# A change to a kernel

A Trainium2 kernel in raw Bass. Each change is traced through the code before it is run; then its result is given, and at the end why.

## The inputs

From the reference program:

~~~python
kernel_name = 'mk_gnn_resnorm_d1_gnn_r16_466f2a'
~~~

The reference program's inputs, by name, type and shape:

~~~text
x: float32 [3125, 128]
src: int32 [100000]
dst: int32 [100000]
edge_type_5: int32 [100000]
L0_gnn_W_Q: float32 [5, 8, 128, 16]
L0_gnn_W_K: float32 [5, 8, 128, 16]
L0_gnn_W_V: float32 [5, 8, 128, 16]
L0_gnn_attn_bias: float32 [5, 8]
L0_gnn_out_proj_w: float32 [128, 128]
L0_gnn_out_proj_b: float32 [128]
L0_gnn_ln_gamma: float32 [128]
L0_gnn_ln_beta: float32 [128]
~~~

## The kernel

This version passes the check below. Parts that the changes do not touch are left out, as marked.

~~~python
import concourse.bass as bass
from concourse import mybir
from contextlib import ExitStack
N = 3125
E = 100000
R = 5
H = 8
D = 16
C = 128
NB = 25
NQ = 196
HQ = 98
NT = 4 * NQ
KEYS = N * R
DUP_ROW = KEYS + 128
ROWS = 16128
QW = C + H
AW = C + H
NEG = -1.0e9
FAR = -1.0e30
EPS = 1e-5
SPAN = 24
SLOTS = 64
LC = H + 1
LAG = 23
KR = 26
OR = 25
PF = 3
SEEK = 500
POOL = 11264
TURNS = (2, 5, 8, 11, 14)
NORMS = (5, 6, 7, 13, 14)
FETCH = 2
F32 = mybir.dt.float32
BF16 = mybir.dt.bfloat16
I32 = mybir.dt.int32
U32 = mybir.dt.uint32
ALU = mybir.AluOpType
ACT = mybir.ActivationFunctionType
AX = mybir.AxisListType
def first_quad(b):
    return max(8 * b - 2, 0)
def last_quad(b):
    return min(8 * b + 9, NQ - 1)
def last_block(q):
    return min((16 * q + 58) // 128, NB - 1)
class Own:
    def __init__(self, sems, inc, per):
        self.sems = sems
        self.inc = inc
        self.per = per
    def wait(self, eng, turn):
        n = len(self.sems)
        if n == 1:
            eng.wait_ge(self.sems[0], (turn + 1) * (self.inc * self.per))
        else:
            eng.wait_ge(self.sems[turn % n], (turn // n + 1) * self.inc * self.per)
    def wait_all(self, eng, times):
        for t in range(max(times - len(self.sems), 0), times):
            self.wait(eng, t)
    def end(self, ins, i):
        sem = self.sems[0] if len(self.sems) == 1 else self.sems[i % len(self.sems)]
        for one in ins if isinstance(ins, list) else [ins]:
            one.then_inc(sem, self.inc)
class Counted:
    def __init__(self, sem, per):
        self.sem = sem
        self.per = per
        self.values = []
    def wait(self, eng, turn):
        eng.wait_ge(self.sem, self.values[turn])
    def wait_all(self, eng, times):
        self.wait(eng, times - 1)
    def end(self, ins, i):
        for one in ins if isinstance(ins, list) else [ins]:
            one.then_inc(self.sem, 1)
class Queues:
    def __init__(self, nc, ctx, parent=None):
        self.nc = nc
        self.ctx = ctx
        self.parent = parent
        self.steps = dict(parent.steps) if parent else {}
        names = ("scalar", "vector", "gpsimd", "tensor")
        self.tick = parent.tick if parent else ctx.enter_context(nc.semaphore("tick"))
        self.counts = parent.counts if parent else {k: ctx.enter_context(nc.semaphore("n_" + k)) for k in names}
        self.count = {}
        self.lists = {"sync": [], "scalar": [], "vector": [], "gpsimd": [], "tensor": []}
    def step(self, eng, name, inc, rolled):
        if name in self.steps:
            return
        inc, n, per = (*inc, 1)[:3] if isinstance(inc, tuple) else (inc, 1, 1)
        if inc == 1 and not rolled:
            self.steps[name] = Counted(self.counts[eng], per)
        else:
            self.steps[name] = Own([self.ctx.enter_context(self.nc.semaphore(f"s_{name}_{k}")) for k in range(n)],
                                   inc, per)
    def loop(self, count, body, rolled):
        for eng, name, inc, _, _ in body:
            self.step(eng, name, inc, rolled)
        for key in self.lists:
            mine = [b for b in body if b[0] == key]
            if not mine:
                continue
            if rolled:
                self.lists[key].append((None, mine, count))
            else:
                for i in range(count):
                    for _, name, inc, after, emit in mine:
                        fixed = [a if len(a) == 3 else (a[0], i + a[1]) for a in after]
                        self.lists[key].append((i, name, fixed, lambda e, i=i, emit=emit: emit(e, i)))
    def once(self, eng, name, inc, after, emit):
        self.step(eng, name, inc, False)
        self.lists[eng].append((-1, name, after, lambda e: emit(e, 0)))
    def at(self, eng, name, inc, turn, after, emit):
        self.step(eng, name, inc, False)
        self.lists[eng].append((turn, name, after, emit))
    def number(self):
        self.count = dict(self.parent.count) if self.parent else dict.fromkeys(self.lists, 0)
        for key, entries in self.lists.items():
            for turn, name, *_ in entries:
                if turn is not None and isinstance(self.steps[name], Counted):
                    one = self.steps[name]
                    self.count[key] += one.per
                    assert turn in (-1, len(one.values)), (name, turn, len(one.values))
                    one.values.append(self.count[key])
    def turn(self, eng, mine, i, key):
        for _, name, _, after, emit in mine:
            for a in after:
                if len(a) == 3:
                    self.steps[a[0]].wait_all(eng, a[2])
                elif a[1] == 0 or not isinstance(i, int) or i + a[1] >= 0:
                    self.steps[a[0]].wait(eng, i + a[1])
            if key == "gpsimd":
                eng.sem_inc(self.tick, 1)
            self.steps[name].end(emit(eng, i), i)
# ... lines 136 to 150 left out
class Region:
    def __init__(self, ap):
        self.ap = ap
        self.off = 0
    def take(self, shape, dt=F32, parts=128):
        n = 1
        for k in shape:
            n *= k
        words = n if dt not in (BF16,) else (n + 1) // 2
        a = self.ap[0:parts, self.off:self.off + words]
        self.off += words
        if dt != F32:
            a = a.bitcast(dt)
        names = "abcde"[:len(shape)]
        if len(shape) > 1:
            a = a.rearrange(f"p ({' '.join(names)}) -> p {' '.join(names)}",
                            **{m: k for m, k in zip(names, shape)})
        return a
def build(nc, x, src, dst, typ, wqs, wk, wv, bias, wo, bo, gamma, beta, out):
    ctx = ExitStack()
    with ctx:
        def sb(name, shape, dt=F32):
            return ctx.enter_context(nc.sbuf_tensor(name, shape, dt))
        def ps(name, shape, dt=F32):
            return ctx.enter_context(nc.psum_tensor(name, shape, dt))
        KV = nc.dram_tensor("KVtab", [NB * 640, 2 * C], F32).ap()
        QT = nc.dram_tensor("Qtab", [NB * 640, QW], F32).ap()
        QF = nc.dram_tensor("Qfast", [NB * 640, C], F32).ap()
        MX = nc.dram_tensor("MXtab", [ROWS, H], F32).ap()
        ACC = nc.dram_tensor("ACCtab", [ROWS, AW], F32).ap()
        CT = nc.dram_tensor("Ctab", [NB * 640, 48], BF16).ap()
        LB = [nc.dram_tensor(f"Ltab{b}", [(last_quad(b) - first_quad(b) + 1) * 512, LC], F32).ap() for b in range(NB)]
        ring = sb("ring", [128, KR * 4 * 2 * C])
        pool = sb("pool", [128, POOL])
        wq = sb("wq", [128, R, C])
        xs = sb("xs", [128, NB, C])
        aggT = sb("aggT", [128, NB * 128 + 32])
        hb = sb("hb", [128, 10, C])
        keyf = sb("keyf", [128, NT])
        kvi = sb("kvi", [128, NT], U32)
        relk = sb("relk", [128, NT], BF16)
# ... lines 192 to 196 left out
        beb = sb("beb", [128, C])
        ident = sb("ident", [128, 128])
        identb = sb("identb", [128, 128], BF16)
        pid = sb("pid", [128, 1])
        nk = sb("nk", [128, R, NB])
        io32 = sb("io32", [128, 32], BF16)
        strel = sb("strel", [128, NB], U32)
        n0i = sb("n0i", [1, NQ], I32)
        kbi = sb("kbi", [1, NQ], I32)
        flag = sb("flag", [1, 1], I32)
        pp = [ps(f"pp{i}", [128, 512]) for i in range(8)]
        early = Region(pool[:, :])
        xT = early.take([NB * 128])
        W = early.take([2, R, C])
        stg = early.take([2, R, 2 * C])
        stq = early.take([2, R, QW])
        assert early.off <= POOL
        temp = Region(ring[:, :])
        natd = temp.take([2, 577], I32, HQ)
        nats = temp.take([2, 512], I32, HQ)
        natt = temp.take([2, 512], I32, HQ)
        fd = temp.take([2, 577], F32, HQ)
        fs = temp.take([2, 512], F32, HQ)
        ft = temp.take([2, 512], F32, HQ)
        junk = natd.bitcast(F32)[:, :, 0:576]
        far5 = temp.take([2, 2], I32, 100)
        far5f = temp.take([2, 2], F32, 100)
        cmp1 = temp.take([NB + 1, 200])
        woS = temp.take([C])
        rows = temp.take([NB, SEEK], I32)
        rowsf = rows.bitcast(F32)
        nf = temp.take([NB])
        cnt = temp.take([NB])
        qi = temp.take([NB], U32)
        cnt2 = temp.take([NB])
        stf = temp.take([NB])
        n0f = temp.take([NQ])
        t4 = temp.take([NQ, 4])
        viol = temp.take([4], F32, HQ)
        v196 = temp.take([NQ])
        lim6 = temp.take([NQ])
        v25 = temp.take([2, NB])
        tot = temp.take([8])
        ones = temp.take([1])
        base = temp.take([NB])
        q = Queues(nc, ctx)
        once, loop = q.once, q.loop
        once("gpsimd", "id0", 1, [], lambda e, i: e.memset(ident[:, :], 0.0))
        once("gpsimd", "id", 1, [("id0", None, 1)], lambda e, i: e.affine_select(
            out=ident[:, :], in_=ident[:, :], compare_op=ALU.not_equal, fill=1.0, base=0,
            pattern=[[-1, 128]], channel_multiplier=1))
        once("gpsimd", "pid", 1, [], lambda e, i: e.iota(
# ... lines 249 to 259 left out
        for b in range(NB):
            end = edge
            while end < NQ and last_block(end) == b:
                end += 1
            if end > edge:
                once("gpsimd", "lim6", 1, [], lambda e, i, a=edge, z=end, b=b: e.memset(
                    lim6[:, a:z], float(128 * (b + 1) - 26)))
            edge = end
        once("vector", "nz", 1, [], lambda e, i: e.memset(natd[:, :, :], N))
        once("vector", "nz", 1, [], lambda e, i: e.memset(nats[:, 1, :], 0))
        once("vector", "nz", 1, [], lambda e, i: e.memset(natt[:, 1, :], 0))
        once("vector", "xz", 1, [], lambda e, i: e.memset(xs[:, 24, :], 0.0))
        for c in range(2):
            once("sync", "far", 16, [], lambda e, i, c=c: e.dma_start(
                far5[:, c, :], dst[c * 50000:(c + 1) * 50000].rearrange("(r c) -> r c", c=SEEK)[:, 0:2]))
        once("sync", "nat", 16, [("nz", None, 3)], lambda e, i: e.dma_start(
            natd[0:98, 0, 0:512], dst[0:HQ * 512].rearrange("(r c) -> r c", c=512)))
        once("sync", "nat", 16, [("nz", None, 3)], lambda e, i: e.dma_start(
            natd[0:98, 0, 512:577], dst[512:512 + HQ * 512].rearrange("(r c) -> r c", c=512)[:, 0:65]))
        once("sync", "nat", 16, [("nz", None, 3)], lambda e, i: e.dma_start(
            natd[0:97, 1, 0:512], dst[HQ * 512:195 * 512].rearrange("(r c) -> r c", c=512)))
        once("sync", "nat", 16, [("nz", None, 3)], lambda e, i: e.dma_start(
            natd[0:96, 1, 512:577], dst[99 * 512:195 * 512].rearrange("(r c) -> r c", c=512)[:, 0:65]))
        once("sync", "nat", 16, [("nz", None, 3)], lambda e, i: e.dma_start(
            natd[96:97, 1, 512:577], dst[195 * 512:195 * 512 + 65].rearrange("(r c) -> r c", r=1)))
        once("sync", "nat", 16, [("nz", None, 3)], lambda e, i: e.dma_start(
            natd[97:98, 1, 0:160], dst[195 * 512:E].rearrange("(r c) -> r c", r=1)))
        for t, a in ((nats, src), (natt, typ)):
            once("sync", "nst", 16, [], lambda e, i, t=t, a=a: e.dma_start(
                t[0:98, 0, :], a[0:HQ * 512].rearrange("(r c) -> r c", c=512)))
            once("sync", "nst", 16, [("nz", None, 3)], lambda e, i, t=t, a=a: e.dma_start(
                t[0:97, 1, :], a[HQ * 512:195 * 512].rearrange("(r c) -> r c", c=512)))
            once("sync", "nst", 16, [("nz", None, 3)], lambda e, i, t=t, a=a: e.dma_start(
                t[97:98, 1, 0:160], a[195 * 512:E].rearrange("(r c) -> r c", r=1)))
        once("scalar", "xl", 16, [], lambda e, i: e.dma_start(
            xs[:, 0:24, :], x[0:3072, :].rearrange("(b p) c -> p b c", p=128)))
        once("scalar", "xl", 16, [("xz", None, 1)], lambda e, i: e.dma_start(xs[0:53, 24, :], x[3072:N, :]))
        for k, a in ((0, wk), (1, wv), (2, wqs)):
            for r in range(R):
                once("scalar", "wl" if k < 2 else "wlq", 16, [], lambda e, i, k=k, a=a, r=r: e.dma_start(
                    (wq if k == 2 else W[:, k, :, :])[:, r, :].rearrange("p (k d) -> p k d", d=D), a[r].rearrange("k h d -> h k d")))
        once("scalar", "wlo", 16, [], lambda e, i: e.dma_start(woS[:, :], wo))
        once("scalar", "wlo", 16, [], lambda e, i: e.dma_start(
            bb[:, :, :].rearrange("p r h -> p (r h)"),
            bias.rearrange("r h -> (r h)").partition_broadcast(128)))
        for dst_, a in ((bob, bo), (gab, gamma), (beb, beta)):
            once("scalar", "wlo", 16, [], lambda e, i, d=dst_, a=a: e.dma_start(d[:, :], a.partition_broadcast(128)))
        once("vector", "f5", 1, [("far", None, 2)], lambda e, i: e.tensor_copy(far5f[:, :, :], far5[:, :, :]))
        once("vector", "idb", 1, [("id", None, 1)], lambda e, i: e.tensor_copy(identb[:, :], ident[:, :]))
        for c in range(2):
            once("tensor", "f5b", 1, [("f5", None, 1), ("id", None, 1)], lambda e, i, c=c: e.matmul(
                pp[6][:, c * 100:(c + 1) * 100], far5f[:, c, 0:1].broadcast_to([100, 128]), ident[0:100, 0:100],
                start=True, stop=True))
        once("vector", "cmp", 1, [("f5b", None, 2)], lambda e, i: e.tensor_copy(cmp1[:, 0, :], pp[6][:, 0:200]))
        for b in range(NB):
            once("vector", "cnt", 1, [("cmp", None, 1), ("nf", None, 1)], lambda e, i, b=b: e.tensor_scalar(
                cmp1[:, 1 + b, :], cmp1[:, 0, :], nf[:, b:b + 1], None, ALU.is_lt, op1=ALU.add,
                accum_out=cnt[:, b:b + 1]))
        once("vector", "cnt1", 1, [("cnt", None, NB)], lambda e, i: e.tensor_scalar(
            cnt[:, :], cnt[:, :], -1.0, 0.0, ALU.add, ALU.max))
        once("vector", "qi", 1, [("cnt1", None, 1)], lambda e, i: e.tensor_copy(qi[:, :], cnt[:, :]))
        for b in range(NB):
            once("gpsimd", "rows", (16, 1), [("qi", None, 1)], lambda e, i, b=b: e.indirect_dma_start(
                rows[:, b, :], None, dst.rearrange("(r c) -> r c", c=SEEK),
                bass.IndirectOffsetOnAxis(qi[:, b:b + 1], 0)))
        once("vector", "fd", 1, [("nat", None, 6)], lambda e, i: e.tensor_copy(fd[:, :, :], natd[:, :, :]))
        once("vector", "fs", 1, [("nst", None, 6)], lambda e, i: e.tensor_copy(fs[:, :, :], nats[:, :, :]))
        once("vector", "ft", 1, [("nst", None, 6)], lambda e, i: e.tensor_copy(ft[:, :, :], natt[:, :, :]))
        once("vector", "fkv", 1, [("fs", None, 1), ("ft", None, 1)], lambda e, i: e.scalar_tensor_tensor(
            fs[:, :, :], fs[:, :, :], 5.0, ft[:, :, :], ALU.mult, ALU.add))
        once("vector", "fk", 1, [("fkv", None, 1), ("fd", None, 1)], lambda e, i: e.scalar_tensor_tensor(
            ft[:, :, :], fd[:, :, 0:512], 5.0, ft[:, :, :], ALU.mult, ALU.add))
        def turn(name, plane, need, before):
            for c in range(2):
                for j in range(4):
                    once("tensor", name, 1, [(need, None, 1), ("id", None, 1)] + before,
                         lambda e, i, c=c, j=j: e.transpose(
                             pp[6 + c][:, j * HQ:(j + 1) * HQ], plane[:, c, j:512:4], ident[0:HQ, 0:HQ]))
        def turned(c):
            return pp[6 + c][:, 0:4 * HQ].rearrange("p (j r) -> p r j", j=4)
        def place(t, c):
            return t[:, c * 4 * HQ:(c + 1) * 4 * HQ].rearrange("p (r j) -> p r j", j=4)
        def first_nodes():
            for c in range(2):
                once("tensor", "tn0", 1, [("fd", None, 1), ("id", None, 1)], lambda e, i, c=c: e.matmul(
                    pp[7][:, c * HQ:(c + 1) * HQ], fd[:, c, 0:1].broadcast_to([HQ, 128]), ident[0:HQ, 0:HQ],
                    start=True, stop=True))
        once("vector", "n0f", 1, [("tn0", None, 2)], lambda e, i: e.tensor_copy(n0f[:, :], pp[7][:, 0:NQ]))
        once("vector", "n0i", 1, [("n0f", None, 1)], lambda e, i: e.tensor_copy(n0i[:, :], n0f[0:1, :]))
        once("vector", "kbi", 1, [("n0f", None, 1)], lambda e, i: e.tensor_scalar(
            kbi[:, :], n0f[0:1, :], 5.0, None, ALU.mult))
        once("vector", "v1", 1, [("fd", None, 1)], lambda e, i: e.scalar_tensor_tensor(
            junk[:, :, :], fd[:, :, 1:577], 1.0, fd[:, :, 0:576], ALU.mult, ALU.is_lt, accum_out=viol[:, 0:1]))
# ... lines 353 to 372 left out
        once("vector", "relk", 1, [("pad", None, 1), ("t4", None, 1)], lambda e, i: e.tensor_tensor(
            relk[:, :], cmp1.rearrange("p a b -> p (a b)")[:, 0:NT], t4.rearrange("p a b -> p (a b)"), ALU.add))
        def violations():
            once("tensor", "vt", 1, [("v1", None, 1), ("v2", None, 1), ("v3r", None, 1), ("ones", None, 1),
                                     ("keyf", None, 2)],
                 lambda e, i: e.matmul(pp[7][0:1, 256:260], ones[0:HQ, :], viol[:, :], start=True, stop=True))
        once("vector", "tot", 1, [("vt", None, 1)], lambda e, i: e.tensor_copy(tot[0:1, 0:4], pp[7][0:1, 256:260]))
# ... lines 380 to 389 left out
        once("vector", "stf", 1, [("seek", None, NB), ("cnt1", None, 1)], lambda e, i: e.scalar_tensor_tensor(
            stf[:, :], cnt[:, :], float(SEEK), cnt2[:, :], ALU.mult, ALU.add))
        once("vector", "v4", 1, [("stf", None, 1), ("base", None, 1)], lambda e, i: e.tensor_tensor(
            v25[:, 0, :], stf[:, :], base[:, :], ALU.subtract))
# ... lines 394 to 402 left out
        once("vector", "totr", 1, [("v5r", None, 1), ("v6r", None, 1), ("tot1", None, 1)], lambda e, i: e.tensor_reduce(
            tot[0:1, 6:7], tot[0:1, 0:6], AX.X, ALU.add))
        once("vector", "flag", 1, [("totr", None, 1)], lambda e, i: e.tensor_scalar(
            flag[:, :], tot[0:1, 6:7], 0.0, None, ALU.is_gt))
        def lift(e, b, out_, w, r0, r1):
            return e.matmul(out_, xT[:, b * 128:(b + 1) * 128],
                            w[:, r0:r1, :].rearrange("p r c -> p (r c)"), start=True, stop=True)
        def parts(ap):
            return ap.rearrange("p (r c) -> p r c", c=C)
        def turn_x(b):
            at("tensor", "xt", 1, b, [("xl", None, 2), ("id", None, 1), ("xtc", b - 1)],
               lambda e: e.transpose(pp[5][:, 0:128], xs[:, b, :], ident[:, :]))
            at("scalar", "xtc", 1, b, [("xt", b)], lambda e: e.activation(
                xT[:, b * 128:(b + 1) * 128], pp[5][:, 0:128], ACT.Copy))
        at = q.at
        once("tensor", "wg", 1, [("id", None, 1)],
             lambda e, i: e.transpose(pp[5][:, 0:128], ident[:, :], ident[:, :]))
        q.lists["tensor"].insert(0, q.lists["tensor"].pop())
        first_nodes()
        turn_x(0)
        for b in range(NB):
            if b + 1 < NB:
                turn_x(b + 1)
            at("tensor", "pa", 1, b, [("xtc", b), ("wl", None, 10), ("pk0", b - 2)],
               lambda e, b=b: lift(e, b, pp[b % 2][:, :], W[:, 0, :, :], 0, 4))
            at("scalar", "pk0", 1, b, [("pa", b), ("tabk", b - 2)], lambda e, b=b: e.activation(
                stg[:, b % 2, 0:4, 0:C], parts(pp[b % 2][:, :]), ACT.Copy))
            at("tensor", "pb", 1, b, [("pk1", b - 2)], lambda e, b=b: lift(e, b, pp[2 + b % 2][:, :], W[:, 1, :, :], 0, 4))
            at("scalar", "pk1", 1, b, [("pb", b), ("tabk", b - 2)], lambda e, b=b: e.activation(
                stg[:, b % 2, 0:4, C:2 * C], parts(pp[2 + b % 2][:, :]), ACT.Copy))
            at("tensor", "pc", 1, b, [("pk2", b - 1)], lambda e, b=b: [
                lift(e, b, pp[4][:, 0:C], W[:, 0, :, :], 4, 5), lift(e, b, pp[4][:, C:2 * C], W[:, 1, :, :], 4, 5)][1])
            at("scalar", "pk2", 1, b, [("pc", b), ("tabk", b - 2)], lambda e, b=b: e.activation(
                stg[:, b % 2, 4, :], pp[4][:, 0:2 * C], ACT.Copy))
            at("sync", "tabk", (16, 2), b, [("pk0", b), ("pk1", b), ("pk2", b)], lambda e, b=b: e.dma_start(
                KV[b * 640:(b + 1) * 640, :].rearrange("(p r) c -> p (r c)", r=R),
                stg[:, b % 2, :, :].rearrange("p r c -> p (r c)")))
            if b == TURNS[0]:
                turn("tn", fd, "fd", [("cmp", None, 1), ("n0f", None, 1)])
            elif b == TURNS[1]:
                turn("tv", fs, "fkv", [("reln", None, 2)])
            elif b == TURNS[2]:
                turn("tk", ft, "fk", [("kvi", None, 2)])
            elif b == TURNS[3]:
                violations()
            elif b == TURNS[4]:
                once("tensor", "pfree", 1, [("wlo", None, 5), ("tot", None, 1)],
                     lambda e, i: e.transpose(pp[7][:, 0:128], woS[:, :], ident[:, :]))
        once("vector", "woT", 1, [("pfree", None, 1)], lambda e, i: e.tensor_copy(woT[:, :], pp[7][:, 0:128]))
        slow = Queues(nc, ctx, q)
        for s in range(2):
            slow.once("vector", "stb", 1, [("wlo", None, 5)],
                      lambda e, i, s=s: e.tensor_copy(stq[:, s, :, C:QW], bb[:, :, :]))
        slow.loop(NB, [
            ("tensor", "pd", 1, [("wlq", None, 5), ("pk0", None, NB), ("pk1", None, NB), ("pk2", None, NB), ("pq0", -2)],
             lambda e, b: lift(e, b, pp[b % 2][:, :], wq, 0, 4)),
            ("scalar", "pq0", 1, [("pd", 0), ("tabq", -2)], lambda e, b: e.activation(
                stq[:, b % 2, 0:4, 0:C], parts(pp[b % 2][:, :]), ACT.Copy, scale=0.25)),
            ("tensor", "pe", 1, [("pq1", -2)], lambda e, b: lift(e, b, pp[2 + b % 2][:, 0:C], wq, 4, 5)),
            ("vector", "pq1", 1, [("pe", 0), ("tabq", -2)], lambda e, b: e.tensor_scalar(
                stq[:, b % 2, 4, 0:C], pp[2 + b % 2][:, 0:C], 0.25, None, ALU.mult)),
            ("sync", "tabq", (16, 2), [("pq0", 0), ("pq1", 0), ("stb", None, 2)], lambda e, b: e.dma_start(
                QT[b * 640:(b + 1) * 640, :].rearrange("(p r) c -> p (r c)", r=R),
                stq[:, b % 2, :, :].rearrange("p r c -> p (r c)"))),
# ... lines 467 to 474 left out
        def run(key, e):
# ... lines 476 to 486 left out
            with e.Else():
                quick.emit(key, e)
                if key == "sync":
                    for name, n in quick.ends:
                        quick.steps[name].wait_all(e, n)
            if key == "sync":
                q.steps["tabk"].wait_all(e, NB)
        @block.sync
        def _(e):
            run("sync", e)
        @block.scalar
        def _(e):
            run("scalar", e)
        @block.vector
        def _(e):
            run("vector", e)
        @block.gpsimd
        def _(e):
            run("gpsimd", e)
        @block.tensor
        def _(e):
            run("tensor", e)
def general(q, pp, v):
    once, loop = q.once, q.loop
    KV, QT, MX, ACC = v["KV"], v["QT"], v["MX"], v["ACC"]
    keyf, kvi, ident, pid, aggT = (v[k] for k in ("keyf", "kvi", "ident", "pid", "aggT"))
    room = Region(v["ring"][:, :])
    def sb(name, shape, dt=F32):
        return room.take(shape[1:], dt)
# ... lines 516 to 533 left out
    L = sb("g_L", [128, NT * H])
# ... lines 535 to 542 left out
    X = sb("g_X", [128, H, 128])
    mx = sb("g_mx", [128, H])
    ex = sb("g_ex", [128, H])
    EV = sb("g_EV", [128, AW])
    up = sb("g_up", [128, AW])
    KR, LB0, LB1, TT = pp[0][:, 0:128], pp[1], pp[2], pp[3][:, 0:AW]
    at = bass.ds
    def gather(buf, tab, idx):
        return lambda e, i: e.indirect_dma_start(buf[:, :], None, tab, bass.IndirectOffsetOnAxis(idx[:, 0:1], 0))
    def scatter(buf, tab, idx):
        return lambda e, i: e.indirect_dma_start(tab, bass.IndirectOffsetOnAxis(idx[:, 0:1], 0), buf[:, :], None)
    def row_of(col):
        return lambda e, i: e.matmul(KR, col[:, 0:1].broadcast_to([128, 128]), ident[:, :], start=True, stop=True)
    def spread(e, i):
        for h in range(H):
            last = e.matmul((LB0, LB1)[h // 4][:, (h % 4) * 128:(h % 4 + 1) * 128],
                            lg[:, h:h + 1].broadcast_to([128, 128]), ident[:, :], start=True, stop=True)
        return last
# ... lines 561 to 666 left out
def finish(q, pp, v):
    loop = q.loop
    xs, aggT, woT, bob, gab, beb, out = (v[k] for k in ("xs", "aggT", "woT", "bob", "gab", "beb", "out"))
# ... lines 670 to 676 left out
    q.once("vector", "feps", 1, [], lambda e, i: e.memset(epst[:, :], EPS))
    def stats(p, src, before):
        return [
            ("vector", f"{p}bs", 1, before, lambda e, b: e.bn_stats(st[:, b % 2, :], src(b))),
            ("vector", f"{p}ba", 1, [(f"{p}bs", 0)], lambda e, b: e.bn_aggr(mv[:, b % 2, :], st[:, b % 2, :])),
            ("scalar", f"{p}sq", 1, [(f"{p}ba", 0), ("feps", None, 1)], lambda e, b: e.activation(
                sd[:, b % 2:b % 2 + 1], mv[:, b % 2, 1:2], ACT.Sqrt, bias=epst[:, 0:1])),
            ("vector", f"{p}rc", 1, [(f"{p}sq", 0)], lambda e, b: e.reciprocal(
                sd[:, b % 2:b % 2 + 1], sd[:, b % 2:b % 2 + 1])),
            ("vector", f"{p}nm", 1, [(f"{p}rc", 0)], lambda e, b: e.tensor_scalar(
                src(b), src(b), mv[:, b % 2, 0:1], sd[:, b % 2:b % 2 + 1], ALU.subtract, ALU.mult)),
        ]
# ... lines 689 to 705 left out
def fast(q, pp, v):
    q.ends = []
    at = q.at
    ring, xs, aggT, hb, keyf, kvi, relk, reln = (
        v[k] for k in ("ring", "xs", "aggT", "hb", "keyf", "kvi", "relk", "reln"))
    woT, bb, bob, gab, beb, identb, nk, io32, strel, n0i, kbi = (
        v[k] for k in ("woT", "bb", "bob", "gab", "beb", "identb", "nk", "io32", "strel", "n0i", "kbi"))
    wq, ident = v["wq"], v["ident"]
    pid, KV, QF, CT, LB, out = (v[k] for k in ("pid", "KV", "QF", "CT", "LB", "out"))
# ... lines 715 to 719 left out
    X = room.take([2, H, SLOTS])
# ... lines 721 to 729 left out
    LR = sb("LR", [128, KR, 4, LC])
# ... lines 731 to 747 left out
    at("vector", "npid", 1, 0, [("pid", None, 1)], lambda e: e.tensor_scalar(
        npid[:, :], pid[:, :], -1.0, None, ALU.mult))
    at("vector", "one", 1, 0, [], lambda e: e.memset(one[:, :], 1.0))
    at("vector", "onesr", 1, 0, [], lambda e: e.memset(onesr[:, :], 1.0))
# ... lines 752 to 754 left out
    def values(e, key, table, what, k):
        if k % 8 == 0 or (key, what) not in regs:
            base = k - k % 8
            n = min(8, NQ - base)
            if (key, what) not in regs:
                regs[key, what] = [e.alloc_register(f"{what}{m}") for m in range(8)]
            e.load(regs[key, what][:n], table[0:1, base:base + n])
        top = (N - 1) * (5 if table is kbi else 1)
        return e.snap(regs[key, what][k % 8], min_val=0, max_val=top)
    def gathers(k):
        def emit(e):
            return [e.indirect_dma_start(
                kv[:, k % KR, j, :], None, KV, bass.IndirectOffsetOnAxis(kvi[:, 4 * k + j:4 * k + j + 1], 0))
                for j in range(4)]
        at("gpsimd", "kv", (16, 6, 4), k, [("tabk", None, NB), ("woT", None, 1), ("av", k - KR), ("prod", k - KR), ("kv", k - 6)]
           , emit)
    def spread(k):
        def emit(e):
            for j in range(4):
                last = e.matmul(pp[0][:, j * C:(j + 1) * C],
                                relk[:, 4 * k + j:4 * k + j + 1].broadcast_to([128, 128]), identb[:, :],
                                start=True, stop=True)
            return last
        at("tensor", "bc", 1, k, [("relk", None, 1), ("idb", None, 1), ("pk0", None, NB), ("abs", k - 1)], emit)
        at("scalar", "abs", 1, k, [("bc", k), ("npid", 0), ("oh2", k - 2), ("tabk", None, NB)],
           lambda e: e.activation(ab[:, k % 2, :], pp[0][:, :], ACT.Abs, bias=npid[:, 0:1]))
        at("scalar", "oh1", 1, k, [("abs", k), ("one", 0), ("qe", k - 2)],
           lambda e: e.activation(ohf[:, k % 2, :], ab[:, k % 2, :], ACT.Relu, bias=one[:, 0:1], scale=-1.0))
        at("scalar", "oh2", 1, k, [("abs", k), ("ce", k - OR)],
           lambda e: e.activation(ohr[:, k % OR, :], ab[:, k % 2, :], ACT.Relu, bias=one[:, 0:1], scale=-1.0))
    def load_q(k):
        at("sync", "qw", (16, 3), k, [("tq", None, last_block(k) + 1), ("kbi", None, 1), ("qe", k - 3)],
           lambda e: e.dma_start(qwin[:, k % 3, :], QF[bass.ds(values(e, "sync", kbi, "kq", k), 128), :]))
    def make_q(b, part):
        if part == 0:
            at("tensor", "xq", 1, b, [("pk1", None, NB), ("qd", b - 1)],
               lambda e: e.transpose(pp[1][:, 0:C], xs[:, b, :], ident[:, :]))
            at("scalar", "xqc", 1, b, [("xq", b), ("qc", b - 1), ("tabk", None, NB)],
               lambda e: e.activation(xqT[:, :], pp[1][:, 0:C], ACT.Copy))
        elif part == 1:
            at("tensor", "qa", 1, b, [("xqc", b), ("wlq", None, 5)], lambda e: e.matmul(
                pp[1][:, :], xqT[:, :], wq[:, 0:4, :].rearrange("p r c -> p (r c)"), start=True, stop=True))
            at("scalar", "qb", 1, b, [("qa", b), ("tq", b - 1)], lambda e: e.activation(
                stq[:, 0:4, :], pp[1][:, :].rearrange("p (r c) -> p r c", c=C), ACT.Copy, scale=0.25))
        else:
            at("tensor", "qc", 1, b, [("qb", b)], lambda e: e.matmul(
                pp[1][:, 0:C], xqT[:, :], wq[:, 4, :], start=True, stop=True))
            at("scalar", "qd", 1, b, [("qc", b), ("tq", b - 1)], lambda e: e.activation(
                stq[:, 4, :], pp[1][:, 0:C], ACT.Copy, scale=0.25))
            at("sync", "tq", (16, 2), b, [("qd", b)], lambda e: e.dma_start(
                QF[b * 640:(b + 1) * 640, :].rearrange("(p r) c -> p (r c)", r=R),
                stq[:, :, :].rearrange("p r c -> p (r c)")))
    def queries(k):
        def emit(e):
            for j in range(4):
                last = e.matmul(pp[2 + k % 2][:, j * C:(j + 1) * C], ohf[:, k % 2, j * C:(j + 1) * C],
                                qwin[:, k % 3, :], start=True, stop=True)
            return last
        at("tensor", "qe", 1, k, [("oh1", k), ("qw", k), ("prod", k - 2)], emit)
    def holders(k):
        return [b for b in range(NB) if first_quad(b) <= k <= last_quad(b)]
    written = {}
    def logits(k, part):
        used = [(f"lb{b}", None, last_quad(b) - first_quad(b) + 1) for b in holders(k - KR)] if k >= KR else []
        if part == 0:
            at("vector", "prod", 1, k, [("qe", k), ("kv", k), ("red", k - 1)], lambda e: e.tensor_tensor(
                prod[:, :].rearrange("p (j c) -> p j c", j=4), pp[2 + k % 2][:, :].rearrange("p (j c) -> p j c", j=4),
                kv[:, k % KR, :, 0:C], ALU.mult))
        elif part == 1:
            at("vector", "red", 1, k, [("prod", k), ("ta", k - KR)] + used, lambda e: e.tensor_reduce(
                LR[:, k % KR, :, 0:H], prod[:, :].rearrange("p (j h d) -> p j h d", j=4, d=D), AX.X, ALU.add))
        elif part == 2:
            at("vector", "kc", 1, k, [("keyf", None, 2)] + used, lambda e: e.tensor_copy(
                LR[:, k % KR, :, H], keyf[:, 4 * k:4 * k + 4]))
        else:
            for b in holders(k):
                t = written.get(b, 0)
                written[b] = t + 1
                f = (k - first_quad(b)) * 512
                at("sync", f"lb{b}", 16, t, [("red", k), ("kc", k)], lambda e, b=b, f=f: e.dma_start(
                    LB[b][f:f + 512, :].rearrange("(p j) c -> p (j c)", j=4),
                    LR[:, k % KR, :, :].rearrange("p j c -> p (j c)")))
    def fetch(b):
        n = last_quad(b) - first_quad(b) + 1
        at("gpsimd", "sg", (16, 2), b, [(f"lb{b}", None, n), ("xa", R * b - 1)],
           lambda e: e.indirect_dma_start(lwin[:, :], None, LB[b], bass.IndirectOffsetOnAxis(strel[:, b:b + 1], 0)))
    def maxima(t, part):
        b, r = divmod(t, R)
        win = lwin.rearrange("p (j c) -> p c j", c=LC)
# ... lines 844 to 862 left out
    def exps(t):
        b, r = divmod(t, R)
        def emit(e):
            return [e.activation(X[:, t % 2, h, :], X[:, t % 2, h, :], ACT.Exp, bias=c16[:, r, h:h + 1],
                                 accum_out=sm[:, r, h:h + 1]) for h in range(H)]
        at("scalar", "ex", (1, 1, H), t, [("mu", t), ("ra", b - 1)], emit)
# ... lines 869 to 882 left out
    def load_c(k):
        n = last_block(k) + 1
        at("sync", "cl", (16, 3), k, [("cw", None, n), ("kbi", None, 1), ("ce", k - 3)],
           lambda e: e.dma_start(cwin[:, k % 3, :], CT[bass.ds(values(e, "sync", kbi, "kc", k), 128), :]))
    def bring(k):
        def emit(e):
            for j in range(4):
                for m in range(3):
                    last = e.matmul(pp[4 + k % 2][:, j * 16:(j + 1) * 16], ohr[:, k % OR, j * C:(j + 1) * C],
                                    cwin[:, k % 3, m * 16:(m + 1) * 16], start=(m == 0), stop=(m == 2))
            return last
        at("tensor", "ce", 1, k, [("oh2", k), ("cl", k), ("atn", k - 2)], emit)
    def consts_of(k, lo):
        return pp[4 + k % 2][:, 0:64].rearrange("p (j c) -> p j c", j=4)[:, :, lo:lo + H]
    def shift(k):
        at("vector", "ta", 1, k, [("ce", k), ("te", k - 2), ("red", k)], lambda e: e.tensor_tensor(
            tt[:, k % 2, :, :], LR[:, k % KR, :, 0:H], consts_of(k, 0), ALU.add))
        at("scalar", "te", 1, k, [("ta", k), ("atn", k - 2)], lambda e: e.activation(
            te[:, k % 2, :, :], tt[:, k % 2, :, :], ACT.Exp))
    def weigh(k, part):
        if part == 0:
            at("vector", "on", 1, k, [("reln", None, 2), ("io32", None, 1), ("ag", k - 2)], lambda e: e.tensor_tensor(
# ... lines 905 to 914 left out
    def collect(k):
        def emit(e):
            for j in range(4):
                last = e.matmul(pp[6 + k % 2][:, 0:32], av[:, k % 2, j * C:(j + 1) * C], ohn[:, k % 2, j, :],
                                start=(j == 0), stop=(j == 3))
            return last
        at("tensor", "ag", 1, k, [("av", k), ("on", k), ("aa", k - 2)]
           + [("h0", b) for b in range(NB) if last_quad(b) + 1 == k - 2], emit)
    def gather_in(k):
        def emit(e):
            to = aggT[:, bass.ds(values(e, "vector", n0i, "na", k), 32)]
            return e.tensor_tensor(to, to, pp[6 + k % 2][:, 0:32], ALU.add)
        at("vector", "aa", 1, k, [("ag", k), ("az", 0), ("aa", k - 1), ("n0i", None, 1)], emit)
    def project(b):
        P = pp[6 + (last_quad(b) + 1) % 2][:, 128:256]
        m = b % 10
        def emit(e):
            e.matmul(P, aggT[:, b * 128:(b + 1) * 128], woT[:, :], start=True, stop=False)
            return e.matmul(P, onesr[0:1, :], bob[0:1, :], start=False, stop=True)
        at("tensor", "fo", 1, b, [("aa", min(last_quad(b) + 1, NQ - 1)), ("woT", None, 1), ("h0", b - 1),
                                  ("onesr", 0)], emit)
        at("vector", "h0", 1, b, [("fo", b)] + ([("n2", b - 10), ("od", b // 5 - 2)] if b >= 10 else []),
           lambda e: e.tensor_tensor(hb[:, m, :], P, xs[:, b, :], ALU.add))
    def project_stats(b):
        m = b % 10
        at("vector", "b1", 1, b, [("h0", b)], lambda e: e.bn_stats(st[:, 0, :], hb[:, m, :]))
        at("vector", "b2", 1, b, [("b1", b)], lambda e: e.bn_aggr(mv[:, 0, m, :], st[:, 0, :]))
    def root(g, n):
        m = g % 2 * 5
        at("scalar", f"q{n}", 1, g, [(f"b{2 * n}", 5 * g + 4), ("eps", 0)], lambda e: e.activation(
            sd[:, n - 1, m:m + 5], mv[:, n - 1, m:m + 5, 1], ACT.Sqrt, bias=epst[:, 0:1]))
        at("vector", f"r{n}", 1, g, [(f"q{n}", g)], lambda e: e.reciprocal(sd[:, n - 1, m:m + 5], sd[:, n - 1, m:m + 5]))
    def norm1(b, part):
        g, m = b // 5, b % 10
        y = hb[:, m, :]
        if part == 0:
            at("vector", "n1", 1, b, [("r1", g)], lambda e: e.scalar_tensor_tensor(
                y, y, mv[:, 0, m, 0:1], gab[:, :], ALU.subtract, ALU.mult))
        elif part == 1:
            at("vector", "g1", 1, b, [("n1", b)], lambda e: e.scalar_tensor_tensor(
                y, y, sd[:, 0, m:m + 1], xs[:, b, :], ALU.mult, ALU.add))
        elif part == 2:
            at("vector", "g2", 1, b, [("g1", b)], lambda e: e.tensor_tensor(y, y, beb[:, :], ALU.add))
        elif part == 3:
            at("vector", "b3", 1, b, [("g2", b)], lambda e: e.bn_stats(st[:, 1, :], y))
        else:
            at("vector", "b4", 1, b, [("b3", b)], lambda e: e.bn_aggr(mv[:, 1, m, :], st[:, 1, :]))
    def norm2(g):
        for m in range(5):
            k = g % 2 * 5 + m
            at("vector", "n2", 1, 5 * g + m, [("r2", g)], lambda e, k=k: e.tensor_scalar(
                hb[:, k, :], hb[:, k, :], mv[:, 1, k, 0:1], sd[:, 1, k:k + 1], ALU.subtract, ALU.mult))
        k = g % 2 * 5
        if g < 4:
            at("sync", "od", 16, g, [("n2", 5 * g + 4)], lambda e: e.dma_start(
                out[640 * g:640 * (g + 1), :].rearrange("(b p) c -> p b c", p=128), hb[:, k:k + 5, :]))
        else:
            at("sync", "od", 16, 4, [("n2", 24)], lambda e: e.dma_start(
                out[2560:3072, :].rearrange("(b p) c -> p b c", p=128), hb[:, 0:4, :]))
            at("sync", "od", 16, 5, [("n2", 24)], lambda e: e.dma_start(out[3072:N, :], hb[0:53, 4, :]))
    for b in range(2):
        for part in range(3):
            make_q(b, part)
    for k in range(PF):
        gathers(k)
        load_q(k)
    spread(0)
    spread(1)
    queries(0)
    S = NQ + LAG + 22
    first, begin = {}, 0
    for t in range(R * NB):
        begin = max(begin, last_quad(t // R) + 2 + t % R)
        first[begin] = t
        begin += 2 if t % R == R - 1 else 1
    second = {s + 1: t for s, t in first.items()}
    whole = {s + 2: t // R for s, t in first.items() if t % R == R - 1}
    done = {max(last_quad(b) + LAG + 3, 8 * b + LAG + 12): b for b in range(NB)}
    last = {s: b // 5 for s, b in done.items() if b % 5 == 4}
    norms = {}
    for s, g in last.items():
        for m in range(5):
            norms[s + (NORMS if g < 4 else (3, 4, 5, 6, 7))[m]] = 5 * g + m
    after = {s + (NORMS[4] + 2 if g < 4 else 9): g for s, g in last.items()}
    for s in range(S):
        c = s - LAG
# ... lines 1001 to 1003 left out
        for b in range(NB):
            if min(last_quad(b) + FETCH, NQ - 1) == s + PF:
                fetch(b)
        if s + PF < NQ:
# ... lines 1008 to 1058 left out
        if s in done:
            project(done[s])
        if s - 1 in done:
            project_stats(done[s - 1])
        if s in whole:
            constants(whole[s])
        if s in after:
            root(after[s], 2)
            norm2(after[s])
    q.ends = [(f"lb{b}", last_quad(b) - first_quad(b) + 1) for b in range(NB)] + [("cw", NB), ("tq", NB), ("od", 6)]
_INS = ["x", "src", "dst", "edge_type_5", "L0_gnn_W_Q", "L0_gnn_W_K", "L0_gnn_W_V", "L0_gnn_attn_bias",
        "L0_gnn_out_proj_w", "L0_gnn_out_proj_b", "L0_gnn_ln_gamma", "L0_gnn_ln_beta"]
def kernel(**inputs):
    import numpy as np
    import concourse.bacc as bacc
    from concourse.bass_utils import run_bass_kernel_spmd
    nc = bacc.Bacc("TRN2", target_bir_lowering=False, num_devices=1)
    arrays, args = {}, []
    for name in _INS:
        a = np.ascontiguousarray(inputs[name])
        arrays["in_" + name] = a
        args.append(nc.dram_tensor("in_" + name, a.shape, mybir.dt.from_np(a.dtype), kind="ExternalInput").ap())
    args.append(nc.dram_tensor("out_0", (N, C), F32, kind="ExternalOutput").ap())
    build(nc, *args)
    r = run_bass_kernel_spmd(nc, [arrays], core_ids=[0])
    return r.results[0]["out_0"]
~~~

## The check

Each version is built for the chip and then run in the instruction-level simulator with its race detector on. The run must end, and the outputs must be finite and agree with the reference within bounds. A version can fail by a data race, a semaphore race, a deadlock, NaN or inf, wrong values, a read of memory that it has not written, or a refusal by the build. The simulator fills memory that was never written with NaN and refuses most reads of bytes that still belong to an earlier tile.

## Change 1, to the kernel above

~~~diff
--- before.py
+++ after.py
@@ -26,9 +26,9 @@
 KR = 26
 OR = 25
 PF = 3
-SEEK = 500
+SEEK = 250
 POOL = 11264
-TURNS = (2, 5, 8, 11, 14)
+TURNS = (3, 6, 9, 13, 16, 18, 20)
 NORMS = (5, 6, 7, 13, 14)
 FETCH = 2
 F32 = mybir.dt.float32
@@ -210,6 +210,7 @@
         W = early.take([2, R, C])
         stg = early.take([2, R, 2 * C])
         stq = early.take([2, R, QW])
+        eqs = early.take([R, C])
         assert early.off <= POOL
         temp = Region(ring[:, :])
         natd = temp.take([2, 577], I32, HQ)
@@ -219,9 +220,9 @@
         fs = temp.take([2, 512], F32, HQ)
         ft = temp.take([2, 512], F32, HQ)
         junk = natd.bitcast(F32)[:, :, 0:576]
-        far5 = temp.take([2, 2], I32, 100)
-        far5f = temp.take([2, 2], F32, 100)
-        cmp1 = temp.take([NB + 1, 200])
+        far5 = temp.take([4, 2], I32, 100)
+        far5f = temp.take([4, 2], F32, 100)
+        cmp1 = temp.take([NB + 1, 400])
         woS = temp.take([C])
         rows = temp.take([NB, SEEK], I32)
         rowsf = rows.bitcast(F32)
@@ -269,9 +270,8 @@
         once("vector", "nz", 1, [], lambda e, i: e.memset(nats[:, 1, :], 0))
         once("vector", "nz", 1, [], lambda e, i: e.memset(natt[:, 1, :], 0))
         once("vector", "xz", 1, [], lambda e, i: e.memset(xs[:, 24, :], 0.0))
-        for c in range(2):
-            once("sync", "far", 16, [], lambda e, i, c=c: e.dma_start(
-                far5[:, c, :], dst[c * 50000:(c + 1) * 50000].rearrange("(r c) -> r c", c=SEEK)[:, 0:2]))
+        once("sync", "far", 16, [], lambda e, i: e.dma_start(
+            far5[:, :, :], dst.rearrange("(c r s) -> r c s", c=4, s=SEEK)[:, :, 0:2]))
         once("sync", "nat", 16, [("nz", None, 3)], lambda e, i: e.dma_start(
             natd[0:98, 0, 0:512], dst[0:HQ * 512].rearrange("(r c) -> r c", c=512)))
         once("sync", "nat", 16, [("nz", None, 3)], lambda e, i: e.dma_start(
@@ -295,22 +295,22 @@
             xs[:, 0:24, :], x[0:3072, :].rearrange("(b p) c -> p b c", p=128)))
         once("scalar", "xl", 16, [("xz", None, 1)], lambda e, i: e.dma_start(xs[0:53, 24, :], x[3072:N, :]))
         for k, a in ((0, wk), (1, wv), (2, wqs)):
-            for r in range(R):
-                once("scalar", "wl" if k < 2 else "wlq", 16, [], lambda e, i, k=k, a=a, r=r: e.dma_start(
-                    (wq if k == 2 else W[:, k, :, :])[:, r, :].rearrange("p (k d) -> p k d", d=D), a[r].rearrange("k h d -> h k d")))
+            once("scalar", "wl" if k < 2 else "wlq", 16, [], lambda e, i, k=k, a=a: e.dma_start(
+                (wq if k == 2 else W[:, k, :, :]).rearrange("p r (k d) -> p (r k) d", d=D),
+                a.rearrange("r k h d -> h (r k) d")))
         once("scalar", "wlo", 16, [], lambda e, i: e.dma_start(woS[:, :], wo))
         once("scalar", "wlo", 16, [], lambda e, i: e.dma_start(
             bb[:, :, :].rearrange("p r h -> p (r h)"),
             bias.rearrange("r h -> (r h)").partition_broadcast(128)))
         for dst_, a in ((bob, bo), (gab, gamma), (beb, beta)):
             once("scalar", "wlo", 16, [], lambda e, i, d=dst_, a=a: e.dma_start(d[:, :], a.partition_broadcast(128)))
-        once("vector", "f5", 1, [("far", None, 2)], lambda e, i: e.tensor_copy(far5f[:, :, :], far5[:, :, :]))
+        once("vector", "f5", 1, [("far", None, 1)], lambda e, i: e.tensor_copy(far5f[:, :, :], far5[:, :, :]))
         once("vector", "idb", 1, [("id", None, 1)], lambda e, i: e.tensor_copy(identb[:, :], ident[:, :]))
-        for c in range(2):
+        for c in range(4):
             once("tensor", "f5b", 1, [("f5", None, 1), ("id", None, 1)], lambda e, i, c=c: e.matmul(
                 pp[6][:, c * 100:(c + 1) * 100], far5f[:, c, 0:1].broadcast_to([100, 128]), ident[0:100, 0:100],
                 start=True, stop=True))
-        once("vector", "cmp", 1, [("f5b", None, 2)], lambda e, i: e.tensor_copy(cmp1[:, 0, :], pp[6][:, 0:200]))
+        once("vector", "cmp", 1, [("f5b", None, 4)], lambda e, i: e.tensor_copy(cmp1[:, 0, :], pp[6][:, 0:400]))
         for b in range(NB):
             once("vector", "cnt", 1, [("cmp", None, 1), ("nf", None, 1)], lambda e, i, b=b: e.tensor_scalar(
                 cmp1[:, 1 + b, :], cmp1[:, 0, :], nf[:, b:b + 1], None, ALU.is_lt, op1=ALU.add,
@@ -409,31 +409,47 @@
                             w[:, r0:r1, :].rearrange("p r c -> p (r c)"), start=True, stop=True)
         def parts(ap):
             return ap.rearrange("p (r c) -> p r c", c=C)
-        def turn_x(b):
-            at("tensor", "xt", 1, b, [("xl", None, 2), ("id", None, 1), ("xtc", b - 1)],
-               lambda e: e.transpose(pp[5][:, 0:128], xs[:, b, :], ident[:, :]))
-            at("scalar", "xtc", 1, b, [("xt", b)], lambda e: e.activation(
-                xT[:, b * 128:(b + 1) * 128], pp[5][:, 0:128], ACT.Copy))
         at = q.at
+        def turn_x(b, before):
+            P = pp[4 + b % 2][:, 256:384]
+            at("tensor", "xt", 1, b, [("xl", None, 2), ("id", None, 1), ("pk2", b - 4), ("xtc", b - 2)],
+               lambda e: e.transpose(P, xs[:, b, :], ident[:, :]))
+            return lambda: at("scalar", "xtc", 1, b, [("xt", b)] + before, lambda e: e.activation(
+                xT[:, b * 128:(b + 1) * 128], P, ACT.Copy))
+        def early_q(b):
+            P = pp[6]
+            at("tensor", "ea", 1, b, [("wlq", None, 1), ("keyf", None, 2), ("eb", b - 1)],
+               lambda e: lift(e, b, P[:, :], wq, 0, 4))
+            at("vector", "eq0", 1, b, [("ea", b), ("tp", b - 1)], lambda e: e.tensor_scalar(
+                eqs[:, 0:4, :], parts(P[:, :]), 0.25, None, ALU.mult))
+            at("tensor", "ec", 1, b, [("eq0", b)], lambda e: lift(e, b, P[:, 0:C], wq, 4, 5))
+            at("vector", "eb", 1, b, [("ec", b), ("tp", b - 1)], lambda e: e.tensor_scalar(
+                eqs[:, 4, :], P[:, 0:C], 0.25, None, ALU.mult))
+            at("sync", "tp", (16, 2), b, [("eb", b)], lambda e: e.dma_start(
+                QF[b * 640:(b + 1) * 640, :].rearrange("(p r) c -> p (r c)", r=R),
+                eqs.rearrange("p r c -> p (r c)")))
         once("tensor", "wg", 1, [("id", None, 1)],
              lambda e, i: e.transpose(pp[5][:, 0:128], ident[:, :], ident[:, :]))
         q.lists["tensor"].insert(0, q.lists["tensor"].pop())
         first_nodes()
-        turn_x(0)
+        turn_x(0, [])()
+        turn_x(1, [])()
         for b in range(NB):
-            if b + 1 < NB:
-                turn_x(b + 1)
-            at("tensor", "pa", 1, b, [("xtc", b), ("wl", None, 10), ("pk0", b - 2)],
+            at("tensor", "pa", 1, b, [("xtc", b), ("wl", None, 2), ("pk0", b - 2)],
                lambda e, b=b: lift(e, b, pp[b % 2][:, :], W[:, 0, :, :], 0, 4))
             at("scalar", "pk0", 1, b, [("pa", b), ("tabk", b - 2)], lambda e, b=b: e.activation(
                 stg[:, b % 2, 0:4, 0:C], parts(pp[b % 2][:, :]), ACT.Copy))
             at("tensor", "pb", 1, b, [("pk1", b - 2)], lambda e, b=b: lift(e, b, pp[2 + b % 2][:, :], W[:, 1, :, :], 0, 4))
             at("scalar", "pk1", 1, b, [("pb", b), ("tabk", b - 2)], lambda e, b=b: e.activation(
                 stg[:, b % 2, 0:4, C:2 * C], parts(pp[2 + b % 2][:, :]), ACT.Copy))
-            at("tensor", "pc", 1, b, [("pk2", b - 1)], lambda e, b=b: [
-                lift(e, b, pp[4][:, 0:C], W[:, 0, :, :], 4, 5), lift(e, b, pp[4][:, C:2 * C], W[:, 1, :, :], 4, 5)][1])
+            turned_x = turn_x(b + 2, [("pc", b)]) if b + 2 < NB else None
+            at("tensor", "pc", 1, b, [("pk2", b - 2), ("xtc", b)], lambda e, b=b: [
+                lift(e, b, pp[4 + b % 2][:, 0:C], W[:, 0, :, :], 4, 5),
+                lift(e, b, pp[4 + b % 2][:, C:2 * C], W[:, 1, :, :], 4, 5)][1])
             at("scalar", "pk2", 1, b, [("pc", b), ("tabk", b - 2)], lambda e, b=b: e.activation(
-                stg[:, b % 2, 4, :], pp[4][:, 0:2 * C], ACT.Copy))
+                stg[:, b % 2, 4, :], pp[4 + b % 2][:, 0:2 * C], ACT.Copy))
+            if turned_x:
+                turned_x()
             at("sync", "tabk", (16, 2), b, [("pk0", b), ("pk1", b), ("pk2", b)], lambda e, b=b: e.dma_start(
                 KV[b * 640:(b + 1) * 640, :].rearrange("(p r) c -> p (r c)", r=R),
                 stg[:, b % 2, :, :].rearrange("p r c -> p (r c)")))
@@ -445,6 +461,8 @@
                 turn("tk", ft, "fk", [("kvi", None, 2)])
             elif b == TURNS[3]:
                 violations()
+            elif b in TURNS[5:]:
+                early_q(TURNS.index(b) - 5)
             elif b == TURNS[4]:
                 once("tensor", "pfree", 1, [("wlo", None, 5), ("tot", None, 1)],
                      lambda e, i: e.transpose(pp[7][:, 0:128], woS[:, :], ident[:, :]))
@@ -454,7 +472,7 @@
             slow.once("vector", "stb", 1, [("wlo", None, 5)],
                       lambda e, i, s=s: e.tensor_copy(stq[:, s, :, C:QW], bb[:, :, :]))
         slow.loop(NB, [
-            ("tensor", "pd", 1, [("wlq", None, 5), ("pk0", None, NB), ("pk1", None, NB), ("pk2", None, NB), ("pq0", -2)],
+            ("tensor", "pd", 1, [("wlq", None, 1), ("pk0", None, NB), ("pk1", None, NB), ("pk2", None, NB), ("pq0", -2)],
              lambda e, b: lift(e, b, pp[b % 2][:, :], wq, 0, 4)),
             ("scalar", "pq0", 1, [("pd", 0), ("tabq", -2)], lambda e, b: e.activation(
                 stq[:, b % 2, 0:4, 0:C], parts(pp[b % 2][:, :]), ACT.Copy, scale=0.25)),
@@ -783,25 +801,26 @@
         at("scalar", "oh2", 1, k, [("abs", k), ("ce", k - OR)],
            lambda e: e.activation(ohr[:, k % OR, :], ab[:, k % 2, :], ACT.Relu, bias=one[:, 0:1], scale=-1.0))
     def load_q(k):
-        at("sync", "qw", (16, 3), k, [("tq", None, last_block(k) + 1), ("kbi", None, 1), ("qe", k - 3)],
+        at("sync", "qw", (16, 3), k, [("tp", None, 2), ("tq", max(last_block(k) - 2, -1)), ("kbi", None, 1), ("qe", k - 3)],
            lambda e: e.dma_start(qwin[:, k % 3, :], QF[bass.ds(values(e, "sync", kbi, "kq", k), 128), :]))
     def make_q(b, part):
+        n = b - 2
         if part == 0:
-            at("tensor", "xq", 1, b, [("pk1", None, NB), ("qd", b - 1)],
+            at("tensor", "xq", 1, n, [("pk1", None, NB), ("qd", n - 1)],
                lambda e: e.transpose(pp[1][:, 0:C], xs[:, b, :], ident[:, :]))
-            at("scalar", "xqc", 1, b, [("xq", b), ("qc", b - 1), ("tabk", None, NB)],
+            at("scalar", "xqc", 1, n, [("xq", n), ("qc", n - 1), ("tabk", None, NB)],
                lambda e: e.activation(xqT[:, :], pp[1][:, 0:C], ACT.Copy))
         elif part == 1:
-            at("tensor", "qa", 1, b, [("xqc", b), ("wlq", None, 5)], lambda e: e.matmul(
+            at("tensor", "qa", 1, n, [("xqc", n), ("wlq", None, 1)], lambda e: e.matmul(
                 pp[1][:, :], xqT[:, :], wq[:, 0:4, :].rearrange("p r c -> p (r c)"), start=True, stop=True))
-            at("scalar", "qb", 1, b, [("qa", b), ("tq", b - 1)], lambda e: e.activation(
+            at("scalar", "qb", 1, n, [("qa", n), ("tq", n - 1)], lambda e: e.activation(
                 stq[:, 0:4, :], pp[1][:, :].rearrange("p (r c) -> p r c", c=C), ACT.Copy, scale=0.25))
         else:
-            at("tensor", "qc", 1, b, [("qb", b)], lambda e: e.matmul(
+            at("tensor", "qc", 1, n, [("qb", n)], lambda e: e.matmul(
                 pp[1][:, 0:C], xqT[:, :], wq[:, 4, :], start=True, stop=True))
-            at("scalar", "qd", 1, b, [("qc", b), ("tq", b - 1)], lambda e: e.activation(
+            at("scalar", "qd", 1, n, [("qc", n), ("tq", n - 1)], lambda e: e.activation(
                 stq[:, 4, :], pp[1][:, 0:C], ACT.Copy, scale=0.25))
-            at("sync", "tq", (16, 2), b, [("qd", b)], lambda e: e.dma_start(
+            at("sync", "tq", (16, 2), n, [("qd", n)], lambda e: e.dma_start(
                 QF[b * 640:(b + 1) * 640, :].rearrange("(p r) c -> p (r c)", r=R),
                 stq[:, :, :].rearrange("p r c -> p (r c)")))
     def queries(k):
@@ -972,9 +991,6 @@
             at("sync", "od", 16, 4, [("n2", 24)], lambda e: e.dma_start(
                 out[2560:3072, :].rearrange("(b p) c -> p b c", p=128), hb[:, 0:4, :]))
             at("sync", "od", 16, 5, [("n2", 24)], lambda e: e.dma_start(out[3072:N, :], hb[0:53, 4, :]))
-    for b in range(2):
-        for part in range(3):
-            make_q(b, part)
     for k in range(PF):
         gathers(k)
         load_q(k)
@@ -1065,7 +1081,7 @@
         if s in after:
             root(after[s], 2)
             norm2(after[s])
-    q.ends = [(f"lb{b}", last_quad(b) - first_quad(b) + 1) for b in range(NB)] + [("cw", NB), ("tq", NB), ("od", 6)]
+    q.ends = [(f"lb{b}", last_quad(b) - first_quad(b) + 1) for b in range(NB)] + [("cw", NB), ("tq", NB - 2), ("tp", 2), ("od", 6)]
 _INS = ["x", "src", "dst", "edge_type_5", "L0_gnn_W_Q", "L0_gnn_W_K", "L0_gnn_W_V", "L0_gnn_attn_bias",
         "L0_gnn_out_proj_w", "L0_gnn_out_proj_b", "L0_gnn_ln_gamma", "L0_gnn_ln_beta"]
 def kernel(**inputs):
~~~

### Trace

**Step 1. The hunks, in order.**
- Constants: `SEEK` 500→250; `TURNS` goes from five to seven entries.
- Early region: `eqs` [5,128] is added in `pool`.
- Temp region in `ring`: `far5`, `far5f` and `cmp1` grow; `rows` shrinks through `SEEK`.
- `far`: one DMA instead of two.
- Weights: one DMA per tensor, so `wl` has 2 turns and `wlq` 1.
- `f5b`: four matmuls into pp[6]; `cmp` reads 400 columns.
- `turn_x`: banks 4 and 5, columns 256:384, two blocks ahead; `pc`/`pk2` alternate banks 4 and 5.
- `early_q`: bank 6, `ea`, `eq0`, `ec`, `eb`, `tp`; it writes QF blocks 0 and 1.
- `load_q` waits on `tp` and `tq`; `make_q` turns are shifted by two; the two initial `make_q` blocks are gone; `q.ends` is adjusted.

**Step 2. Space.** Early words: 3200 + 1280 + 2560 + 1360 + 640 = 9040, below 11264. In temp, `cmp1` adds 26·200 = 5200 words, `rows` saves 25·250 = 6250, and the far pair adds 8, so the total falls. The `pool` and `ring` allocations keep their sizes.

**Step 3. Boundary search.** E/250 = 400 rows. `"(c r s) -> r c s"` with c=4, s=250 gives r=100, and `[:, :, 0:2]` matches `far5` [100,4,2]. Four matmuls fill columns 0:400, 1600 bytes, inside one bank. `cmp` waits for four. The count sums 400 comparisons, and row order does not matter. After subtracting 1 and clamping, indices are 0..399, valid for the 400-row view. `stf` multiplies by `SEEK`. The `seek` lines are left out. `("far", None, 1)` matches the single DMA.

**Step 4. Weight loads.** The destination `p r (k d) -> p (r k) d` is [128,40,16]; r steps 128 = 8·16, so r and k merge. The source `r k h d -> h (r k) d` merges too, since r steps 8·128·16. Each of the 128 partitions takes 40 runs, about 320 descriptors per engine, far below 65,535. `wait_all(2)` on one semaphore asks 32, all of both DMAs. `wlq` asks 16. All printed waits were changed to 2 or 1.

**Step 5. Banks 4 and 5.** Tensor at b=0: pa, pb, xt(2) in bank 4, pc(0) in bank 4. xt(2) waits `xtc` 0, so the scalar read of bank 4 is over. `xtc`(2) waits `pc` 0, so no scalar read meets that matmul. At b=2: xt(4) waits `pk2` 0 and `xtc` 2; pc(2) waits the same. At b=22: xt(24) waits `pk2` 20 and `xtc` 22. At b=23 and 24 no transpose is made. `pc` with start=True clears bits and not the data in 256:384, and nothing accumulates there. Could scalar deadlock? `xtc`(b+2) follows `pk2`(b), which already needs pc(b), and pc(b) needs only older scalar work. No cycle.

**Step 6. `early_q`.** It runs at b=18 and b=20 with turns 0 and 1. `ea` waits `("keyf", None, 2)`, the last visible evacuation from the turns using bank 6. `eq0` reads before `ec` overwrites, and `ea`(1) waits `eb` 0. `eq0`(1) waits `tp` 0 before rewriting `eqs`. `tp` waits `eb`, whose vector count also covers `eq0`. Vector's earlier work needs tensor only up to `vt` at b=13; `woT` is queued after `eb`. Sync holding at `tp`(0) blocks tabk 19, but `ec` is already ahead of pa(19), so it clears. The [P,·] PSUM reads into SBUF are legal on VectorE.

**Step 7. QF reads.** `load_q` waits both `tp` turns. For last_block 1 the second wait is turn −1, and negative turns are already used in this code, such as `("xtc", b - 1)` at b=0. For last_block 2 it is turn 0, block 2. Does one `tq` turn cover the turn before, on the other semaphore? Yes: `qb`(n) waits `tq` n−1 before `tq` n is issued. Turns n = b−2 start at 0, as the `number` assertion needs, and `q.ends` has 23 + 2.

**Step 8. Waits lost with the two `make_q` blocks.** Tensor lost `pk1` NB before qe(0) writes pp[2]. qe(0) waits `oh1` 0, a later value of the same scalar counter, which closes it. Banks 4 and 5 close similarly through `oh2`. Bank 6 closes through `av`, a vector count after `eb`.

**Step 9. `qwin`.** Formerly the first `qw` DMA waited on `tq`, behind `xqc`'s `("tabk", None, NB)`. Now it waits only on `tp` and `kbi`. If `qwin` overlaid `stg`, no wait would order it after tabk 23 and 24. Its allocation is left out. Known candidates, `X` 1024, `ohr` 6400, `ohf` 1024, `ab` 512, `prod` 512, `xqT` 128, `stq` 640 and `av` 1024, could fill 11264 exactly if `ab` is bf16, which leaves `qwin` a separate tensor. That is suggestive, not proof.

**Step 10. `eqs` under the fast buffers.** `tp`(1) reads pool words 8400..9040. It is waited on only by sync in `load_q`. Scalar's abs/oh1/oh2 for k=0 and 1 wait `tabk` only, and the Trainium skill states that DMA completion is not FIFO per issuing engine. From k=2, bc(2) follows qe(0), which needs `qw` and so `tp`. So no wait on `tp` itself covers slots 0 and 1 of `ab`, `ohf` or `ohr`, should they lie on those words. The layout is left out, so neither printed line shows a collision.

**Step 11. Weighing.** Arithmetic, counts, banks and queue order close on printed lines. The riskiest new access is the `eqs` reuse of `pool`; for QF itself `("tp", None, 2)` closes the read. The remaining doubt is a data race that depends on unseen placement. The forecast is a pass, with a data race as the main alternative.

Verdict before the run: it passes the check (chance of passing: 64 in 100).

### Result

The version passed the check.

## Why change 1 passed

A near version deadlocked:

~~~text
DeadlockException: Deadlock detected!
simulate(): machine quiescent with 10 timeline(s) still parked — deadlock:
  The program has branches, so an instruction said to be still to come may never run.
  Core 0: PE is stuck at I-28254 (Matmult, kernel.py:814): s_wlq_0 (Sem110) is 16 and must be >= 80. Everything found on this core that adds to it has run; ACT I-5935 (DMACopy, kernel.py:298) is the last in program order.
  Core 0: PL is stuck at I-23857 (RegisterMove, just before kernel.py:859): s_lb0_0 (Sem174) is 48 and must be >= 160. SP I-463 (DMACopy, kernel.py:853) would add 16, but comes 2 instructions after I-460, where SP is stuck; 6 more instructions would add to it.
[cut]
~~~

From that version to this one:

~~~diff
--- before.py
+++ after.py
@@ -812,5 +812,5 @@
                lambda e: e.activation(xqT[:, :], pp[1][:, 0:C], ACT.Copy))
         elif part == 1:
-            at("tensor", "qa", 1, n, [("xqc", n), ("wlq", None, 5)], lambda e: e.matmul(
+            at("tensor", "qa", 1, n, [("xqc", n), ("wlq", None, 1)], lambda e: e.matmul(
                 pp[1][:, :], xqT[:, :], wq[:, 0:4, :].rearrange("p r c -> p (r c)"), start=True, stop=True))
             at("scalar", "qb", 1, n, [("qa", n), ("tq", n - 1)], lambda e: e.activation(
~~~

The merged weight load turns five `wlq` increments into one, so every wait on that name must shrink with it. Here `once("scalar", "wl" if k < 2 else "wlq", 16, ...)` now runs once for `k == 2` and leaves the semaphore at 16. `wait_all(eng, times)` on a one-semaphore `Own` waits for turn `times - 1`, which for `wl` and `wlq` is `times * 16`. The new `qa` line asks `("wlq", None, 1)`, so 16; `ea` and `pd` ask the same. `pa` asks `("wl", None, 2)`, 32, matching two DMAs.

The near version differs only in `("wlq", None, 5)` on `qa`. That asks 5 · 16 = 80, and the message says PE is stuck because `s_wlq_0` "is 16 and must be >= 80", with everything found that adds to it already run. The Pool wait follows, likely as a consequence: `fetch(0)` needs ten `lb0` stores, 160, and has three, 48, with SP itself stuck before the store that would add 16.

The rule comes from the code's `wait` arithmetic and is confirmed by the message. In the kernel before the change `("wlq", None, 5)` was right, because a loop over `R` issued five DMAs.

The trace in hindsight. Step 4 decided it: it recounted `wl` as 32 and `wlq` as 16 and found all printed waits changed, the very line the near version missed. Step 10 has two false steps of wording. "waited on only by sync in `load_q`": `q.ends` also holds `("tp", 2)`. "wait `tabk` only": `abs` also waits `bc` and `npid`, `oh1` waits `abs` and `one`, and `oh2` waits `abs` (their `qe` and `ce` turns are negative at k=0 and 1). Step 9 guesses at a left-out layout (its sum, 11264, is right), and step 10 rests on that layout too. Step 3 leaves the `seek` lines open. The pass shows that the checker found no race on `qwin` or `eqs`; it settles nothing about the chip.

To carry over. When several DMAs that increment one semaphore are merged, list every wait on that name, including those in other functions, and recompute its threshold from the new number of increments.
